# A change to a kernel

A Trainium2 kernel in Tile. Each change is traced through the code before it is run; then its result is given, and at the end why.

## The reference

~~~python
import numpy as np
import jax
import jax.numpy as jnp
def _softmax(x, axis=-1):
    return jax.nn.softmax(x, axis=axis)
def _gelu(x):
    return jax.nn.gelu(x, approximate=True)
def _silu(x):
    return jax.nn.silu(x)
def _sigmoid(x):
    return jax.nn.sigmoid(x)
def _layernorm(x, axis=-1, eps=1e-05):
    m = jnp.mean(x, axis=axis, keepdims=True)
    v = jnp.var(x, axis=axis, keepdims=True)
    return (x - m) / jnp.sqrt(v + eps)
def _scatter_add(tgt, idx, src, axis=0):
    return tgt.at[idx].add(src)
def _segment_sum(src, seg, n):
    return jax.ops.segment_sum(src, seg, n)
kernel_name = 'mk_gnn_ffn_d1_gnn_r8_3a3d5f'
def setup_inputs(seed: int=0):
    np.random.seed(seed)
    _w = jnp.asarray
    def _rec_inputs():
        import jax
        import jax.numpy as jnp
        _gk = jax.random.key(seed)
        x = -0.0003713 + 1 * jax.random.normal(jax.random.fold_in(_gk, 1), (6250, 256), jnp.float32)
        _s = jax.random.randint(jax.random.fold_in(_gk, 2), (50000,), 0, 6250, jnp.int32)
        _d = jax.random.randint(jax.random.fold_in(_gk, 3), (50000,), 0, 6250, jnp.int32)
        _loop = jnp.arange(6250, dtype=jnp.int32)
        src = jnp.concatenate([_s, _d, _loop])
        dst = jnp.concatenate([_d, _s, _loop])
        _o = jnp.argsort(dst, stable=True)
        src = src[_o]
        dst = dst[_o]
        return (x, src, dst)
    x, src, dst = _rec_inputs()
    def _L0_gnn_setup():
        import jax, jax.numpy as jnp
        import numpy as np
        N_NODES = 6250
        N_EDGES = 200000
        IN_FEATS = 256
        N_HIDDEN = 256
        key = jax.random.key(seed)
        k1, k2, k3, k4 = jax.random.split(key, 4)
        features = jax.random.normal(k1, (N_NODES, IN_FEATS), dtype=jnp.float32)
        edge_src = jax.random.randint(k2, (N_EDGES,), 0, N_NODES, dtype=jnp.int32)
        edge_dst = jax.random.randint(k3, (N_EDGES,), 0, N_NODES, dtype=jnp.int32)
        W = jax.random.normal(k4, (IN_FEATS, N_HIDDEN), dtype=jnp.float32) * (1.0 / np.sqrt(IN_FEATS))
        b = jnp.zeros((N_HIDDEN,), dtype=jnp.float32)
        return {'features': features, 'edge_src': edge_src, 'edge_dst': edge_dst, 'W': W, 'b': b}
    _L0_gnn_all = _L0_gnn_setup()
    _L0_gnn_in = {k: v for k, v in _L0_gnn_all.items() if k in ('W', 'b')}
    del _L0_gnn_all
    def _L0_ffn_setup():
        import jax, jax.numpy as jnp
        import numpy as np
        TOP_K = 2
        LN_EPS = 1e-05
        key = jax.random.key(seed)
        ks = jax.random.split(key, 8)
        B, S, D, E, H = (16, 1024, 256, 8, 1024)
        x = jax.random.normal(ks[0], (B, S, D), dtype=jnp.float32)
        Wr = jax.random.normal(ks[1], (D, E), dtype=jnp.float32) * 0.1
        br = jnp.zeros((E,), dtype=jnp.float32)
        ln_g = jnp.ones((E, D), dtype=jnp.float32)
        ln_b = jnp.zeros((E, D), dtype=jnp.float32)
        W1 = jax.random.normal(ks[2], (E, D, H), dtype=jnp.float32) * (1.0 / np.sqrt(D))
        b1 = jnp.zeros((E, H), dtype=jnp.float32)
        W2 = jax.random.normal(ks[3], (E, H, D), dtype=jnp.float32) * (1.0 / np.sqrt(H))
        b2 = jnp.zeros((E, D), dtype=jnp.float32)
        return {'x': x, 'Wr': Wr, 'br': br, 'ln_g': ln_g, 'ln_b': ln_b, 'W1': W1, 'b1': b1, 'W2': W2, 'b2': b2}
    _L0_ffn_all = _L0_ffn_setup()
    _L0_ffn_in = {k: v for k, v in _L0_ffn_all.items() if k in ('Wr', 'br', 'ln_g', 'ln_b', 'W1', 'b1', 'W2', 'b2')}
    del _L0_ffn_all
    return {'x': x, 'src': src, 'dst': dst, 'L0_gnn_W': _L0_gnn_in['W'], 'L0_gnn_b': _L0_gnn_in['b'], 'L0_ffn_Wr': _L0_ffn_in['Wr'], 'L0_ffn_br': _L0_ffn_in['br'], 'L0_ffn_ln_g': _L0_ffn_in['ln_g'], 'L0_ffn_ln_b': _L0_ffn_in['ln_b'], 'L0_ffn_W1': _L0_ffn_in['W1'], 'L0_ffn_b1': _L0_ffn_in['b1'], 'L0_ffn_W2': _L0_ffn_in['W2'], 'L0_ffn_b2': _L0_ffn_in['b2']}
def reference(x, src, dst, L0_gnn_W, L0_gnn_b, L0_ffn_Wr, L0_ffn_br, L0_ffn_ln_g, L0_ffn_ln_b, L0_ffn_W1, L0_ffn_b1, L0_ffn_W2, L0_ffn_b2):
    import jax
    import jax.numpy as jnp
    def _L0_gnn_ref(features, edge_src, edge_dst, W, b):
        import jax, jax.numpy as jnp
        import numpy as np
        N_NODES = 6250
        N_EDGES = 200000
        IN_FEATS = 256
        N_HIDDEN = 256
        ones = jnp.ones(edge_src.shape[0], dtype=features.dtype)
        out_deg = jax.ops.segment_sum(ones, edge_src, num_segments=N_NODES)
        in_deg = jax.ops.segment_sum(ones, edge_dst, num_segments=N_NODES)
        norm_src = jax.lax.rsqrt(jnp.maximum(out_deg, 1.0))
        norm_dst = jax.lax.rsqrt(jnp.maximum(in_deg, 1.0))
        xw = features @ W
        msg = xw[edge_src] * norm_src[edge_src][:, None]
        agg = jax.ops.segment_sum(msg, edge_dst, num_segments=N_NODES)
        h = agg * norm_dst[:, None] + b
        return jax.nn.relu(h)
    def _L0_ffn_ref(x, Wr, br, ln_g, ln_b, W1, b1, W2, b2):
        import jax, jax.numpy as jnp
        import numpy as np
        TOP_K = 2
        LN_EPS = 1e-05
        B, S, D = x.shape
        N = B * S
        xt = x.reshape(N, D)
        logits = xt @ Wr + br
        probs = jax.nn.softmax(logits, axis=-1)
        top_p, top_idx = jax.lax.top_k(probs, TOP_K)
        weights = top_p / top_p.sum(axis=-1, keepdims=True)
        mu = xt.mean(axis=-1, keepdims=True)
        var = ((xt - mu) ** 2).mean(axis=-1, keepdims=True)
        xn = (xt - mu) * jax.lax.rsqrt(var + LN_EPS)
        xe = xn[None, :, :] * ln_g[:, None, :] + ln_b[:, None, :]
        h = jax.nn.gelu(jnp.einsum('end,edh->enh', xe, W1) + b1[:, None, :], approximate=False)
        y = jnp.einsum('enh,ehd->end', h, W2) + b2[:, None, :]
        y_tok = jnp.transpose(y, (1, 0, 2))
        sel = jnp.take_along_axis(y_tok, top_idx[:, :, None], axis=1)
        out = (weights[:, :, None] * sel).sum(axis=1)
        return out.reshape(B, S, D)
    x = x + _L0_gnn_ref(_layernorm(x, axis=-1), src, dst, L0_gnn_W, L0_gnn_b)
    x = x + _L0_ffn_ref(_layernorm(x, axis=-1)[None], L0_ffn_Wr, L0_ffn_br, L0_ffn_ln_g, L0_ffn_ln_b, L0_ffn_W1, L0_ffn_b1, L0_ffn_W2, L0_ffn_b2)[0]
    return x
_drawn_inputs = setup_inputs
def setup_inputs(seed=0):
    import zlib
    import numpy as np
    out = dict(_drawn_inputs(seed))
    spreads = {'L0_gnn_b': (0.0, 0.1),
     'L0_ffn_br': (0.0, 0.1),
     'L0_ffn_ln_g': (1.0, 0.2),
     'L0_ffn_ln_b': (0.0, 0.1),
     'L0_ffn_b1': (0.0, 0.1),
     'L0_ffn_b2': (0.0, 0.1)}
    factors = {}
    for name, (base, spread) in spreads.items():
        noise = np.random.default_rng([zlib.crc32(name.encode()), seed]).standard_normal(out[name].shape)
        drawn = base * np.exp(spread * noise) if base else spread * noise
        out[name] = jnp.asarray(drawn.astype(out[name].dtype))
    for name, factor in factors.items():
        out[name] = (out[name] * factor).astype(out[name].dtype)
    return out
~~~

## The kernel

This version passes the check below. Parts that the changes do not touch are left out, as marked.

~~~python
from contextlib import ExitStack
from functools import partial
import concourse.bass as bass
import concourse.tile as tile
from concourse import mybir
from concourse._compat import with_exitstack
from concourse.masks import make_identity
F32 = mybir.dt.float32
BF16 = mybir.dt.bfloat16
I32 = mybir.dt.int32
AF = mybir.ActivationFunctionType
ALU = mybir.AluOpType
AX = mybir.AxisListType
PSUM = bass.MemoryType.PSUM
DRAM = bass.MemoryType.DRAM
P = 128
EPS = 1e-5
@with_exitstack
def gnn_then_moe(
    ctx: ExitStack,
    tc: tile.TileContext,
    x: bass.AP,
    src: bass.AP,
    dst: bass.AP,
    gnn_w: bass.AP,
    gnn_b: bass.AP,
    wr: bass.AP,
    br: bass.AP,
    wcat: bass.AP,
    out: bass.AP,
):
    nc = tc.nc
    N, D = x.shape
    NE = src.shape[0]
    E = wr.shape[1]
    KD = D // P
    WROW = wcat.shape[1]
    H = (WROW - 2 * KD - D) * P // (KD * P + D + 1)
    HC = H // P
    NT = -(-N // P)
    NPAD = NT * P
    LASTROWS = N - (NT - 1) * P
    GT = 7
    NG = NT // GT
    assert NT % GT == 0
    FULL = NE // P
    REST = NE - FULL * P
    NCH = FULL + (1 if REST else 0)
    CE = 14
    HALF = CE // 2
    BE = CE * P
    NBE = -(-NE // BE)
    LASTE = NE - (NBE - 1) * BE
    LASTC = -(-LASTE // P)
    NCOL = NBE * CE
    assert NBE <= P
    WIN = P
    NOWHERE = -1000000
    GC = 32
    LO = P
    NHI = NT
    NCP = -(-NCH // GC) * GC
    MW = D + 4
    NMSG = 42
    LEAD = 12
    BEHIND = 10
    TB = 256
    SB = TB // P
    NB = (2 * N + E * (TB - 1)) // TB
    GS = (5, 5, 5, 4, 4, 4, 4, 4, 4, 3, 3, 2, 2)
    assert sum(GS) == NT
    GMAX = max(GS)
    STEPN = BE * N / NE
    STEPN = int(STEPN * 16) / 16
    SLACK = 48.0
    CLOSE = []
    for t in range(NT):
        CLOSE.append(min(NBE - 1, max(0, -int(-((t + 1) * P + SLACK) // STEPN) - 1)))
    CLOSE[NT - 1] = NBE - 1
    for t in range(NT):
        for b in range(CLOSE[t] + 1, NBE):
            assert STEPN * b - SLACK >= (t + 1) * P or t == NT - 1
    SEGN, OVER = 1024, 256
    RING = SEGN + OVER
    NSEG = max(1, -(-(NPAD - OVER) // SEGN))
    def seg(b):
        return min(NSEG - 1, int(max(0.0, STEPN * b - SLACK) // SEGN))
    for t in range(NT):
        assert 0 <= t * P - SEGN * seg(CLOSE[t]) <= RING - P
    STEPS = []
    for g in range(len(GS) - 1):
        n = P * sum(GS[: g + 1])
        full = (2 * n - E * TB // 2 + TB // 4) / TB - 2 * (1 - n / N) - 0.25
        if 2 * n > E * TB * 5 / 4 - 1:
            full = max(full, E - 2)
        STEPS.append(max(0, int(full)) - sum(STEPS) if n > E * P else 0)
    n = P * sum(GS[:-1])
    SURE = min(sum(STEPS), max(0, (2 * n - E * (TB - 1)) // TB))
    STEPS.append(NB - SURE)
    LIKELY = -(-(2 * N + E * TB // 2) // TB) + 1 - sum(STEPS[:-1])
    PARTS = (LIKELY, 3, STEPS[-1] - LIKELY - 3)
    assert min(PARTS) > 0
    MMAX = max(STEPS)
    CAPR = -(-N // TB) * TB + TB
    BLANK = E * CAPR
    GONE = BLANK + TB
    NXS = GONE + 2 * P
    XW = D + 4
    OW2 = KD * H
    OB1 = OW2 + HC * D
    OG = OB1 + HC
    OB = OG + KD
    OB2 = OB + KD
    assert WROW == OB2 + D
    dram = ctx.enter_context(tc.tile_pool(name="dram", bufs=1, space=DRAM))
    const = ctx.enter_context(tc.tile_pool(name="const", bufs=1))
    route = ctx.enter_context(tc.tile_pool(name="route", bufs=1))
    ytab = dram.tile([NPAD, D], F32, name="ytab")
    ptab = dram.tile([NPAD, 3 * D], BF16, name="ptab")
    stray = dram.tile([NPAD + P, MW], F32, name="stray")
    strayT = dram.tile([P, KD + 1, NPAD], F32, name="strayT")
    xs = dram.tile([NXS, XW], F32, name="xs")
    ys = dram.tile([sum(STEPS[:-1]), P, SB, D], F32, name="ys")
    wr_sb = const.tile([P, KD, E], F32, name="wr_sb")
    gw_sb = const.tile([P, KD, D], F32, name="gw_sb")
    gb_sb = const.tile([P, D], F32, name="gb_sb")
    br_sb = const.tile([P, E], F32, name="br_sb")
    split = LASTROWS // 32 * 32
    msgp = ctx.enter_context(tc.tile_pool(name="msg", bufs=1))
    msgs = msgp.tile([P, NMSG * MW], F32, name="msgs")
    msg = [msgs[:, i * MW : (i + 1) * MW] for i in range(NMSG)]
    NPART = 3
    PW = NPART * D
    PWB = PW + 12
    NMSB = NMSG * MW * 2 // PWB
    msb = [msgs[:].bitcast(BF16)[:, i * PWB : (i + 1) * PWB] for i in range(NMSB)]
    SWITCH = 12 * CE
    assert SWITCH % NMSG == 0 and NMSB > LEAD + 2
    assert NMSG <= NCH - 1 and NMSG <= 2 * GC
    edges = ctx.enter_context(tc.tile_pool(name="edges", bufs=1))
    srcT = edges.tile([P, NCOL], I32, name="srcT")
    relT = edges.tile([P, NCOL], F32, name="relT")
    win_i = edges.tile([1, NBE], I32, name="win_i")
    iota_w = edges.tile([P, WIN], F32, name="iota_w")
    def rsqrt(pool, v, n, tag, eps=None):
        if eps is not None:
            w = pool.tile([P, n], F32, tag=tag + "_w", name=tag + "_w")
            nc.vector.tensor_scalar(w, v, eps, None, op0=ALU.add)
            v = w
        half = pool.tile([P, n], I32, tag=tag + "_i", name=tag + "_i")
        nc.vector.tensor_scalar(half, v.bitcast(I32), 1, None, op0=ALU.logical_shift_right)
        guess = pool.tile([P, n], I32, tag=tag + "_g", name=tag + "_g")
        nc.vector.tensor_scalar(guess, half, -1.0, 1597463007.0, op0=ALU.mult, op1=ALU.add)
        y = guess.bitcast(F32)
        a = pool.tile([P, n], F32, tag=tag + "_a", name=tag + "_a")
        r = pool.tile([P, n], F32, tag=tag + "_r", name=tag + "_r")
        hv = pool.tile([P, n], F32, tag=tag + "_h", name=tag + "_h")
        nc.vector.tensor_scalar(hv, v, -0.5, None, op0=ALU.mult)
        for _ in range(3):
            if n == 1:
                nc.vector.scalar_tensor_tensor(a, y, hv, y, op0=ALU.mult, op1=ALU.mult)
            else:
                nc.vector.tensor_tensor(a, y, y, ALU.mult)
                nc.vector.tensor_tensor(a, a, hv, ALU.mult)
            nc.vector.scalar_tensor_tensor(r, a, 1.5, y, op0=ALU.add, op1=ALU.mult)
            y = r
        return r
    early_stack = ExitStack()
    early = early_stack.enter_context(tc.tile_pool(name="early", bufs=1))
    xres = early.tile([P, NT, D], F32, name="xres")
    in_rows = {n: early.tile([NBE, BE], I32, name=f"{n}_rows") for n in ("src", "dst")}
    s_f, dst_f = (in_rows[n][:].bitcast(F32) for n in ("src", "dst"))
    inside = s_f
    flag_i = early.tile([1, 1], I32, name="flag_i")
    starts = list(range(0, NCP, GC))
    with tc.manual_schedule(), tc.tile_pool(
        name="hl", bufs=1
    ) as hl, tc.tile_pool(
        name="rows", bufs=1
    ) as rows, tc.tile_pool(
        name="s1o", bufs=2
    ) as s1o, tc.tile_pool(
        name="rowsp", bufs=2, space=PSUM
    ) as rowsp, tc.tile_pool(
        name="s1h", bufs=1, space=PSUM
    ) as s1h:
        flat = hl.tile([P, NCP], I32, name="src_flat")
        lo = hl.tile([P, NCP], BF16, name="src_lo")
        hi = hl.tile([P, NCP], BF16, name="src_hi")
        iota_lo = hl.tile([P, LO, GC], BF16, name="iota_lo")
        iota_hi = hl.tile([P, NHI, GC], BF16, name="iota_hi")
        zeros = const.tile([P, SB * XW], F32, name="zeros")
        if FULL < NCP:
            nc.vector.memset(flat[:, FULL:NCP], NPAD - 1)
        low = (NBE - 1) // 32 * 32
        nc.vector.memset(in_rows["src"][low:, :], 0)
        nc.vector.memset(in_rows["dst"][low:, :], NOWHERE)
        nc.vector.memset(xres[:, NT - 1, :], 0.0)
        nc.vector.memset(zeros, 0.0)
        first_i = rows.tile([NMSG, P], I32, name="first_i")
        nc.scalar.dma_start(first_i, src[: NMSG * P].rearrange("(c p) -> c p", p=P))
        nc.sync.dma_start(flat[:, :FULL], src[: FULL * P].rearrange("(p c) -> p c", p=P))
        if REST:
            nc.sync.dma_start(
                flat[:REST, FULL:NCH], src[FULL * P :].rearrange("(p c) -> p c", c=1)
            )
        for name, v in (("src", src), ("dst", dst)):
            for b0, b1 in ((0, 48), (48, NBE - 1)):
                nc.scalar.dma_start(
                    in_rows[name][b0:b1, :],
                    v[b0 * BE : b1 * BE].rearrange("(p c) -> p c", c=BE),
                )
            nc.scalar.dma_start(
                in_rows[name][NBE - 1 : NBE, :LASTE],
                v[(NBE - 1) * BE :].rearrange("(p c) -> p c", p=1),
            )
        for g in range(NG):
            t0, t1 = g * GT, min((g + 1) * GT, NT - 1)
            nc.sync.dma_start(
                xres[:, t0:t1, :],
                x[t0 * P : t1 * P, :].rearrange("(t p) d -> p t d", p=P),
            )
        for r0, r1 in ((0, split), (split, LASTROWS)):
            nc.sync.dma_start(
                xres[r0:r1, NT - 1, :], x[(NT - 1) * P + r0 : (NT - 1) * P + r1, :]
            )
        nc.sync.dma_start(gw_sb, gnn_w.rearrange("(k p) d -> p k d", p=P))
        nc.sync.dma_start(wr_sb, wr.rearrange("(k p) e -> p k e", p=P))
        nc.sync.dma_start(
            gb_sb, bass.AP(tensor=gnn_b.tensor, offset=gnn_b.offset, ap=[[0, P], [1, D]])
        )
        nc.sync.dma_start(
            br_sb, bass.AP(tensor=br.tensor, offset=br.offset, ap=[[0, P], [1, E]])
        )
        nc.sync.dma_start(
            xs[BLANK : BLANK + TB, :].rearrange("(p s) d -> p (s d)", p=P), zeros
        )
        sflat = strayT.rearrange("p k n -> p (k n)")
        whole = (KD + 1) * NPAD // 512 * 512
        nc.sync.dma_start(
            sflat[:, :whole].rearrange("p (a c) -> p a c", c=512),
            zeros[:, None, :512].to_broadcast([P, whole // 512, 512]),
        )
        if whole < (KD + 1) * NPAD:
            nc.sync.dma_start(sflat[:, whole:], zeros[:, : (KD + 1) * NPAD - whole])
        def steps_of(v, pattern, base=0, by=0):
            nc.gpsimd.iota(v, pattern=pattern, base=base, channel_multiplier=by,
                           allow_small_or_imprecise_dtypes=True)
        steps_of(iota_hi, [[1, NHI], [0, GC]])
        steps_of(iota_lo, [[1, LO], [0, GC]])
        ident = const.tile([P, P], F32, name="ident")
        make_identity(nc, ident)
        pcol = const.tile([P, 1], F32, name="pcol")
        steps_of(pcol, [[0, 1]], 0, 1)
        steps_of(iota_w, [[1, WIN]])
        for i in range(NMSG):
            nc.gpsimd.memset(msg[i][:, D : D + 1], 1.0)
        after = const.tile([P, P], F32, name="after")
        nc.gpsimd.memset(after, 1.0)
        nc.gpsimd.affine_select(
            out=after, in_=after, compare_op=ALU.is_gt, fill=0.0, base=0,
            pattern=[[1, P]], channel_multiplier=-1,
        )
        ones = const.tile([P, P], F32, name="ones")
        nc.gpsimd.memset(ones, 1.0)
        tok1 = const.tile([P, NT], F32, name="tok1")
        steps_of(tok1, [[P, NT]], 1, 1)
        order = const.tile([P, E], F32, name="order")
        steps_of(order, [[-1, E]], E)
        first_row = const.tile([P, E], F32, name="first_row")
        steps_of(first_row, [[CAPR, E]])
        step_no = const.tile([P, MMAX], F32, name="step_no")
        steps_of(step_no, [[1, MMAX]])
        first_f = rows.tile([NMSG, P], F32, name="first_f")
        nc.scalar.copy(first_f, first_i)
        ptF = rowsp.tile([P, 4, P], F32, tag="ptE", name="ptF")
        nc.tensor.transpose(ptF[:, 0, :NMSG], first_f, ident[:NMSG, :NMSG])
        firstT = rows.tile([P, NMSG], I32, name="firstT")
# ... lines 279 to 286 left out
        def digits(v, lo, hi, n):
            for op, by, to in ((ALU.bitwise_and, LO - 1, lo), (ALU.logical_shift_right, 7, hi)):
                part = rows.tile([P, NCP], I32, tag="part", name="part")[:, :n]
                nc.vector.tensor_scalar(part, v, by, None, op0=op)
                nc.vector.tensor_copy(to, part)
        digits(flat, lo, hi, NCP)
        hist = s1h.tile([P, NT], F32, name="hist")
        chunks = iter(starts)
        def counts(m):
            for _, c0 in zip(range(m), chunks):
                oh_hi = s1o.tile([P, NHI, GC], BF16, tag="oh_hi", name="oh_hi")
# ... lines 298 to 301 left out
                oh_lo = s1o.tile([P, LO, GC], BF16, tag="oh_lo", name="oh_lo")
# ... lines 303 to 312 left out
        sums = rows.tile([P, NT], F32, name="sums")
        mean_n = rows.tile([P, NT], F32, name="mean_n")
        sqs = rows.tile([P, NT], F32, name="sqs")
        junk = rows.tile([P, D], F32, name="junk")
        srcP = srcT.rearrange("p (b j) -> p j b", j=CE)
        relP = relT.rearrange("p (b j) -> p j b", j=CE)
        def turn(v, to, j0):
            m = min(4, CE - j0)
            pt = rowsp.tile([P, 4, P], F32, tag="ptE", name="ptE")
            for j in range(j0, j0 + m):
                nc.tensor.transpose(
                    pt[:, j - j0, :NBE], v[:, j * P : (j + 1) * P], ident[:NBE, :NBE]
                )
            nc.scalar.copy(to[:, j0 : j0 + m, :], pt[:, :m, :NBE])
        counts(5)
        ident_b = rows.tile([P, P], BF16, name="ident_b")
        nc.vector.tensor_copy(ident_b, ident)
        lo_e = rows.tile([P, NMSG], BF16, name="lo_e")
        hi_e = rows.tile([P, NMSG], BF16, name="hi_e")
        digits(firstT, lo_e, hi_e, NMSG)
        loT = rows.tile([P, NMSG, P], BF16, name="loT")
        ohe_hi = rows.tile([P, NMSG, NHI], BF16, name="ohe_hi")
        for c0 in range(0, NMSG, GC):
            n = min(GC, NMSG - c0)
            oh_lo = s1o.tile([P, LO, GC], BF16, tag="oh_lo", name="oh_lo")
# ... lines 338 to 345 left out
            for d0 in range(0, n, 4):
                m = min(4, n - d0)
                ptb = rowsp.tile([P, 4, P], BF16, tag="ptB", name="ptB")
# ... lines 349 to 352 left out
        late = rows.tile([NBE, 1], F32, name="late")
# ... lines 354 to 356 left out
        base = rows.tile([NBE, 1], F32, name="base")
# ... lines 358 to 363 left out
        top = rows.tile([NBE, 1], F32, name="top")
# ... lines 365 to 367 left out
        w_f = rows.tile([NBE, 1], F32, name="w_f")
        nc.vector.tensor_tensor(w_f, dst_f[:, 0:1], top, ALU.min)
        nc.vector.tensor_tensor(w_f, w_f, base, ALU.max)
        rel = rows.tile([NBE, BE], F32, name="rel")
# ... lines 372 to 377 left out
        win_f = rows.tile([NBE, 1], F32, name="win_f")
# ... lines 379 to 387 left out
        for n, one in enumerate(turns):
# ... lines 389 to 393 left out
            if n == 5:
                wrow = rowsp.tile([1, P], F32, tag="wrow", bufs=1, name="wrow")
                nc.tensor.transpose(wrow[:, :NBE], win_f, ident[:NBE, :NBE])
                within = rows.tile([NBE, 1], F32, name="within")
# ... lines 398 to 404 left out
                total = rowsp.tile([P, 1], F32, tag="total", bufs=1, name="total")
                nc.tensor.matmul(total, ones[:NBE, :], within, start=True, stop=True)
        nc.vector.tensor_copy(win_i, wrow[:, :NBE])
        flag_f = rows.tile([1, 1], F32, name="flag_f")
# ... lines 409 to 412 left out
        dump_xs = const.tile([P, 2], F32, name="dump_xs")
        dump_out = const.tile([P, 2], F32, name="dump_out")
        valid = const.tile([P, 1], F32, name="valid")
# ... lines 416 to 426 left out
        deg = rows.tile([P, NT], F32, name="deg")
        nc.vector.tensor_scalar(deg, hist, 1.0, None, op0=ALU.max)
        both = rows.tile([P, 2, NT], F32, name="both")
# ... lines 430 to 432 left out
        rest = rows.tile([P, 2, NT], F32, name="rest")
        parts = [rows.tile([P, 2, NT], BF16, name=f"part{q}") for q in range(3)]
# ... lines 435 to 457 left out
        PK = 5
        per_edge = rows.tile([P, NMSG, 2], F32, name="per_edge")
        for c0 in range(0, NMSG, PK):
            n = min(PK, NMSG - c0)
            pk = rowsp.tile([P, 4, P], F32, tag="ptE", name="pk").rearrange("p a b -> p (a b)")[
# ... lines 463 to 469 left out
            prod = rows.tile([P, PK, 2, NT], F32, tag="prod", name="prod", bufs=2)
# ... lines 471 to 485 left out
    with tc.If(n_stray > 0):
        with tc.tile_pool(name="sl", bufs=1) as sl, tc.tile_pool(
            name="slp", bufs=1, space=PSUM
        ) as slp:
            before = sl.tile([P, P], F32, name="before")
# ... lines 491 to 495 left out
            dump = sl.tile([P, 1], F32, name="dump")
# ... lines 497 to 502 left out
            mine = sl.tile([P, NCOL], F32, name="mine")
# ... lines 504 to 513 left out
            for j in range(CE):
                ptm = slp.tile([P, P], F32, tag="ptm", name="ptm")
# ... lines 516 to 519 left out
            whole_row = sl.tile([P, MW], F32, name="whole_row")
            nc.vector.memset(whole_row[:, D:], 1.0)
            with tc.For_i(0, NCOL, 1) as c:
                scol = sl.tile([P, 1], I32, name="scol")
                nc.vector.tensor_copy(scol, srcT[:, bass.ds(c, 1)])
                dcol = sl.tile([P, 1], F32, name="dcol")
                nc.vector.tensor_copy(dcol, mine[:, bass.ds(c, 1)])
                raw = sl.tile([P, D], F32, name="raw")
# ... lines 528 to 532 left out
                dT = slp.tile([P, P], F32, name="dT")
                nc.tensor.transpose(dT, dcol.to_broadcast([P, P]), ident)
                same = sl.tile([P, P], F32, name="same")
# ... lines 536 to 538 left out
                earlier = sl.tile([P, P], F32, name="earlier")
                dup = sl.tile([P, 1], F32, name="dup")
# ... lines 541 to 544 left out
                first = sl.tile([P, 1], F32, name="first")
                nc.vector.tensor_scalar(first, dup, 0.0, None, op0=ALU.is_equal)
                keep = sl.tile([P, 1], F32, name="keep")
# ... lines 548 to 550 left out
                to = sl.tile([P, 1], F32, name="to")
                nc.vector.tensor_tensor(to, dcol, dump, ALU.subtract)
                nc.vector.tensor_tensor(to, to, keep, ALU.mult)
                to_i = sl.tile([P, 1], I32, name="to_i")
                nc.vector.tensor_tensor(to_i, to, dump, ALU.add)
                ps = slp.tile([P, MW], F32, name="ps")
                nc.tensor.matmul(ps, same, whole_row, start=True, stop=True)
                sums = sl.tile([P, MW], F32, name="sums")
# ... lines 559 to 564 left out
            for t in range(NT):
                back = sl.tile([P, MW], F32, tag="back", name="back")
                nc.sync.dma_start(back, stray[t * P : (t + 1) * P, :])
                ptb = slp.tile([P, KD + 1, P], F32, tag="ptb", name="ptb")
# ... lines 569 to 573 left out
                turned = sl.tile([P, KD + 1, P], F32, tag="turned", name="turned")
# ... lines 575 to 577 left out
    ringp = ctx.enter_context(tc.tile_pool(name="ring", bufs=2))
    selp = ctx.enter_context(tc.tile_pool(name="sel", bufs=3))
    s3 = ctx.enter_context(tc.tile_pool(name="s3", bufs=2))
    r = ctx.enter_context(tc.tile_pool(name="r", bufs=1))
    fin = ctx.enter_context(tc.tile_pool(name="fin", bufs=2))
    fw = ctx.enter_context(tc.tile_pool(name="fw", bufs=2))
    fh = ctx.enter_context(tc.tile_pool(name="fh", bufs=1))
    mps = ctx.enter_context(tc.tile_pool(name="mps", bufs=2, space=PSUM))
    misc = ctx.enter_context(tc.tile_pool(name="misc", bufs=2, space=PSUM))
    ftp = ctx.enter_context(tc.tile_pool(name="ftp", bufs=1, space=PSUM))
    fhp = ctx.enter_context(tc.tile_pool(name="fhp", bufs=2, space=PSUM))
    fyp = ctx.enter_context(tc.tile_pool(name="fyp", bufs=1, space=PSUM))
    cv_stack = ExitStack()
    cv = cv_stack.enter_context(tc.tile_pool(name="cv", bufs=2))
# ... lines 592 to 598 left out
    cnt = [route.tile([P, E], F32, name=f"cnt{i}") for i in range(2)]
    gone_to = [route.tile([P, E], F32, name=f"gone_to{i}") for i in range(2)]
    left_i = route.tile([1, 1], I32, name="left_i")
    to_all = route.tile([P, SB * (sum(STEPS) + 1)], I32, name="to_all")
# ... lines 603 to 608 left out
    def register(engine, ap, top):
        _, (v,) = nc.values_load_multi_w_load_instructions(
            ap, engines=(engine,), min_val=0, max_val=top,
            skip_runtime_bounds_check_because="made from counts that stay in range",
            bass_reorder=False,
        )
        return v
    def psum():
        return misc.tile([P, 512], F32, tag="misc", name="misc")
    ring = {}
    def open_segment(s):
        v = ring[s] = ringp.tile([P, KD + 1, RING], F32, tag="ring", name="ring")
        n0 = SEGN * s + (OVER if s else 0)
        n1 = min(NPAD, SEGN * s + RING)
        nc.sync.dma_start(v[:, :, n0 - SEGN * s : n1 - SEGN * s], strayT[:, :, n0:n1])
    def finish(b, pm):
        s = seg(b)
        ag = s3.tile([P, D + 1], F32, tag="ag", name="ag")
# ... lines 627 to 652 left out
    def fetch_x(t):
        v = x_of[t] = s3.tile([P, D], F32, tag="x2", name="x2", bufs=17)
        if t < NT - 1:
            nc.sync.dma_start(v, x[t * P : (t + 1) * P, :])
        else:
            nc.vector.memset(v, 0.0)
            for r0, r1 in ((0, split), (split, LASTROWS)):
                nc.sync.dma_start(v[r0:r1, :], x[t * P + r0 : t * P + r1, :])
    def tile_sums(t, sums, c0):
        g, i = place[t]
        if i == 0:
            held[g] = s3.tile([P, GMAX, 2], F32, tag="mv1", name="mv1")
# ... lines 665 to 675 left out
        deg = s3.tile([P, 1], F32, tag="deg", name="deg")
        nc.vector.tensor_scalar(deg, pw[:, D : D + 1], 1.0, None, op0=ALU.max)
        nd = rsqrt(s3, deg, 1, "nd")
        h = s3.tile([P, D], F32, tag="h", name="h")
# ... lines 680 to 685 left out
        st = s3.tile([P, 6], F32, tag="bnst", name="bnst")
# ... lines 687 to 700 left out
    def running(bufs, first, n):
        a, d, i = first, 1, 0
        while d < n:
            b = bufs[i % 2]
            nc.vector.tensor_copy(b[:, :d], a[:, :d])
            nc.vector.tensor_tensor(b[:, d:n], a[:, d:n], a[:, : n - d], ALU.add)
            a, d, i = b, 2 * d, i + 1
        return a
    def route_group(g, t0, mv1):
# ... lines 710 to 715 left out
        rowt = s3.tile([P, GMAX, XW], F32, tag="rowt", name="rowt")
        mv2 = s3.tile([P, GMAX, 2], F32, tag="mv2", name="mv2")
        logits = r.tile([P, GMAX, E], F32, tag="logits", name="logits")[:, :n, :]
        turned = {}
        for q in range(n + 2):
            if q < n:
# ... lines 722 to 725 left out
                st = s3.tile([P, 6], F32, tag="bnst", name="bnst")
# ... lines 727 to 739 left out
            if 0 <= q - 1 < n:
# ... lines 741 to 744 left out
                turned[i] = s3.tile([P, KD, P], F32, tag="xtT", name="xtT", bufs=3)
# ... lines 746 to 748 left out
        shift = s3.tile([P, GMAX], F32, tag="shift", name="shift")[:, :n]
# ... lines 750 to 752 left out
        def lane(v):
            return v[:, :, None].to_broadcast([P, n, E])
        def small(name, w):
            return r.tile([P, w], F32, tag=f"{name}{w}", name=name)
        def wide(name, w=n):
            return r.tile([P, w, E], F32, tag=f"{name}{w}", name=name)
# ... lines 759 to 839 left out
        pos_i = s3.tile([P, 2 * GMAX], I32, tag="pos_i", name="pos_i")
        nc.vector.tensor_copy(pos_i[:, : 2 * n], pos)
        def send(s, i):
            j = s * n + i
            sc = nc.gpsimd.indirect_dma_start(
                out=xs,
                out_offset=bass.IndirectOffsetOnAxis(ap=pos_i[:, j : j + 1], axis=0),
                in_=rowt[:, i, :], in_offset=None,
            )
            for o in scatters + reads + fills:
                tc.declare_no_dep(sc.ins, o.ins, reason="rows of other tokens")
            scatters.append(sc)
        fills = []
        if last_group:
# ... lines 854 to 858 left out
            end_i = r.tile([1, E], I32, name="end_i")
# ... lines 860 to 879 left out
        fb_i = r.tile([P, E], I32, tag="fb_i", name="fb_i")
# ... lines 881 to 884 left out
        fb_j = r.tile([P, E], I32, tag="fb_j", name="fb_j")
# ... lines 886 to 915 left out
        code = s3.tile([P, MMAX], F32, tag="code", name="code", bufs=4)
# ... lines 917 to 935 left out
        row_i = s3.tile([1, MMAX], I32, tag="row_i", name="row_i", bufs=4)
# ... lines 937 to 941 left out
        wrow_i = s3.tile([1, MMAX], I32, tag="wrow_i", name="wrow_i", bufs=4)
# ... lines 943 to 952 left out
    def add_up(rows, to, pair):
        ad = nc.gpsimd.indirect_dma_start(
            out=out, out_offset=bass.IndirectOffsetOnAxis(ap=to, axis=0),
            in_=rows, in_offset=None, compute_op=ALU.add,
        )
        for o in pair:
            tc.declare_no_dep(ad.ins, o.ins, reason="a token is once in a block")
        pair.append(ad)
        adds.append(ad)
    def take_back(m):
        while len(back) < m and taken[0] < len(kept):
            n, to_i = kept[taken[0]]
            rows = [msg[(NCK + SB * taken[0] + s) % NMSG] for s in range(SB)]
            for s in range(SB):
                nc.sync.dma_start(rows[s][:, :D], ys[n, :, s, :])
            back.append((rows, to_i))
            taken[0] += 1
    def add_back():
        if back:
            rows, to_i = back.pop(0)
            pair = []
            for s in range(SB):
                add_up(rows[s][:, :D], to_i[:, s : s + 1], pair)
    taken = [0]
    def expert_steps(todo, forever):
        def load(batch, i):
            g, code, row_i, wrow_i = batch
            rv = register(mybir.EngineType.SP, row_i[0:1, i : i + 1], BLANK)
            xin = fin.tile([P, SB, XW], F32, tag="xin", name="xin")
            reads.append(nc.sync.dma_start(
                xin, xs[bass.ds(rv, TB), :].rearrange("(s p) d -> p s d", p=P)
            ))
            wv = register(mybir.EngineType.SP, wrow_i[0:1, i : i + 1], (E - 1) * P)
            w = wgt[0].tile([P, WROW], F32, tag="w", name="w")
            nc.sync.dma_start(w, wcat[bass.ds(wv, P), :])
            return w, xin, code[:, i : i + 1]
        def turn_in(step):
            w, xin, code = step
            pt = ftp.tile([P, KD, TB], F32, tag="ptf", name="ptf")
# ... lines 992 to 996 left out
            xeT = fw.tile([P, KD, TB], F32, tag="xeT", name="xeT")
# ... lines 998 to 1002 left out
            to = fin.tile([P, SB], F32, tag="to", name="to")
            nc.vector.scalar_tensor_tensor(
                to, xin[:, :, D], 0.0, dump_out, op0=ALU.is_equal, op1=ALU.mult
            )
            to_i = to_all[:, SB * counted[0] : SB * (counted[0] + 1)]
            counted[0] += 1
            nc.vector.scalar_tensor_tensor(
                to_i, xin[:, :, D], -1.0, to, op0=ALU.add, op1=ALU.add
            )
            gate = fin.tile([P, SB], F32, tag="gate", name="gate")
            is1 = fin.tile([P, SB], F32, tag="is1", name="is1")
            nc.vector.tensor_tensor(gate, xin[:, :, D + 1], xin[:, :, D + 2], ALU.subtract)
            nc.vector.scalar_tensor_tensor(
                is1, xin[:, :, D + 3], code, gate, op0=ALU.is_equal, op1=ALU.mult,
            )
            nc.vector.tensor_tensor(gate, is1, xin[:, :, D + 2], ALU.add)
            return w, xeT, to_i, gate
        def put_by():
            while stores:
                yo, to_i = stores.pop(0)
                n = len(kept)
                nc.sync.dma_start(ys[n], yo)
                kept.append((n, to_i))
        ahead = None
        while True:
            if ahead is None:
                put_by()
                while forever and not todo:
                    yield None
                if not todo:
                    return
                ahead = load(*todo.pop(0))
                yield 0.0, XIN_WAIT[0]
                ahead = turn_in(ahead)
                yield 1.0, 1
            w, xeT, to_i, gate = ahead
            ahead = load(*todo.pop(0)) if todo else None
            hT = fh.tile([P, HC, TB], F32, tag="hT", name="hT")
            for c0 in range(0, HC, 2):
                ph = fhp.tile([P, 2, TB], F32, tag="ph", name="ph")
                for c in (c0, c0 + 1):
                    for k in range(KD):
                        nc.tensor.matmul(
                            ph[:, c - c0, :], w[:, k * H + c * P : k * H + (c + 1) * P],
                            xeT[:, k, :], start=(k == 0), stop=(k == KD - 1),
                        )
                    if c == c0:
                        yield 0.88, 0
                if c0 == 2:
                    put_by()
                for c in (c0, c0 + 1):
                    nc.scalar.activation(
                        hT[:, c, :], ph[:, c - c0, :], AF.Gelu,
                        bias=w[:, OB1 + c : OB1 + c + 1],
                    )
                yield 0.88, 0
                if ahead is None and todo and c0 < HC // 2:
                    ahead = load(*todo.pop(0))
            py = fyp.tile([P, SB, D], F32, tag="py", name="py")
            for s in range(SB):
                for c in range(HC):
                    nc.tensor.matmul(
                        py[:, s, :], hT[:, c, s * P : (s + 1) * P],
                        w[:, OW2 + c * D : OW2 + (c + 1) * D],
                        start=(c == 0), stop=(c == HC - 1),
                    )
                    if c % 2:
                        yield 0.88, 0
                if s == 0 and ahead is not None:
                    ahead = turn_in(ahead)
                    yield 1.0, 0
            yb = fin.tile([P, SB, D], F32, tag="yb", name="yb", bufs=1)
            nc.vector.tensor_tensor(
                yb, py, w[:, None, OB2 : OB2 + D].to_broadcast([P, SB, D]), ALU.add
            )
            yo = fin.tile([P, SB, D], F32, tag="yo", name="yo", bufs=3)
            for s in range(SB):
                nc.vector.tensor_scalar(
                    yo[:, s, :], yb[:, s, :], gate[:, s : s + 1], None, op0=ALU.mult
                )
            done[0] += 1
            if deferring[0] and done[0] % 3 == 0:
                stores.append((yo, to_i))
            else:
                pair = []
                sums_out.extend(
                    (now[0] + BEHIND, partial(add_up, yo[:, s, :], to_i[:, s : s + 1], pair))
                    for s in range(SB)
                )
    now = [0]
    XIN_WAIT = [8]
    CHUNKS = [(b, j) for b in range(NBE) for j in range(CE if b < NBE - 1 else LASTC)]
    NCK = len(CHUNKS)
    first_of = {b: i for i, (b, j) in enumerate(CHUNKS) if j == 0}
    end_of = [first_of[b + 1] if b + 1 < NBE else NCK for b in range(NBE)]
    closing = {b: [t for t in range(NT) if CLOSE[t] == b] for b in range(NBE)}
    expect = [
        end_of[CLOSE[sum(GS[: g + 1]) - 1]] + 3 * GS[g] + LEAD + 16 for g in range(len(GS))
    ]
    oh_of = {}
    def gather(i):
        b, j = CHUNKS[i]
        c = b * CE + j
        if i < SWITCH:
            to, table = msg[i % NMSG][:, :D], ytab
        else:
            to, table = msb[(i - SWITCH) % NMSB][:, :PW], ptab
            if i < SWITCH + NMSB:
                nc.vector.memset(msb[i - SWITCH][:, PW : PW + 1], 1.0)
        nc.gpsimd.indirect_dma_start(
            out=to, out_offset=None, in_=table,
            in_offset=bass.IndirectOffsetOnAxis(ap=srcT[:, c : c + 1], axis=0),
        )
    def split_table():
        CV = 2
        def load(t0):
            m = min(CV, NT - t0)
            y = cv.tile([P, CV, D], F32, tag="y", name="y")
            nc.sync.dma_start(
                y[:, :m, :], ytab[t0 * P : (t0 + m) * P, :].rearrange("(t p) d -> p t d", p=P)
            )
            return m, y
        ahead = load(0)
        yield
        for t0 in range(0, NT, CV):
            m, y = ahead
            if t0 + CV < NT:
                ahead = load(t0 + CV)
            part = cv.tile([P, CV, NPART, D], BF16, tag="part", name="part")
            left = cv.tile([P, CV, D], F32, tag="left", name="left")
            nc.scalar.copy(part[:, :m, 0, :], y[:, :m, :])
            yield
            nc.vector.tensor_tensor(left[:, :m, :], y[:, :m, :], part[:, :m, 0, :], ALU.subtract)
            yield
            nc.scalar.copy(part[:, :m, 1, :], left[:, :m, :])
            yield
            nc.vector.tensor_tensor(
                part[:, :m, 2, :], left[:, :m, :], part[:, :m, 1, :], ALU.subtract
            )
            nc.sync.dma_start(
                ptab[t0 * P : (t0 + m) * P, :].rearrange("(t p) c -> p t c", p=P),
                part[:, :m].rearrange("p t q d -> p t (q d)"),
            )
            yield
    def one_hots(b, half):
        n = min(HALF, (CE if b < NBE - 1 else LASTC) - half * HALF)
        if n <= 0:
            return
        c = b * CE + half * HALF
        oh = selp.tile([P, HALF, WIN], F32, tag="oh", name="oh")[:]
        if b * CE >= SWITCH:
            oh = oh.bitcast(BF16)[:, :, :WIN]
        oh_of[b, half] = oh
        nc.vector.tensor_tensor(
            oh[:, :n, :], iota_w[:, None, :].to_broadcast([P, n, WIN]),
            relT[:, c : c + n, None].to_broadcast([P, n, WIN]), ALU.is_equal,
        )
    def run_side(limit):
        spent = 0.0
        while spent < limit:
            able = [t for t in side if t[0] <= now[0]]
            if not able:
                return
            task = min(able, key=lambda t: (t[1], t[0]))
            try:
                cost, wait = next(task[2])
                spent += cost
                task[0] = now[0] + wait
            except StopIteration:
                side.remove(task)
    todo = []
    work = expert_steps(todo, True)
    pace = {"at": 0, "credit": 0.0, "rate": 0.0, "idle": True}
    def run_steps(rate):
        pace["credit"] = min(pace["credit"] + rate, 2.0)
        while pace["credit"] > 0 and pace["at"] <= now[0]:
            took = next(work)
            pace["idle"] = took is None
            if took is None:
                pace["credit"] = 0.0
                return
            pace["credit"] -= took[0]
            pace["at"] = now[0] + took[1]
    splitting = split_table()
    open_segment(0)
    if NSEG > 1:
        open_segment(1)
    one_hots(0, 0)
    pm, later = None, []
    for i, (b, j) in enumerate(CHUNKS):
        now[0] = i
        if i + LEAD < NCK:
            if i + LEAD >= NMSG:
                gather(i + LEAD)
            for waiting in (rows_out, sums_out):
                if waiting and waiting[0][0] <= i:
                    waiting.pop(0)[1]()
                    break
        else:
            pool_stack.close()
            deferring[0] = False
            for _, one in rows_out + sums_out:
                one()
            rows_out.clear()
            sums_out.clear()
            take_back(4)
            if i in (NCK - 6, NCK - 12):
                add_back()
        if j == 0:
            pm = mps.tile([P, D + 1], F32, tag="pm", name="pm")
            for t in sum((closing.get(v, []) for v in ((0, 1, 2) if b == 0 else (b + 2,))), []):
                fetch_x(t)
        half = j // HALF
        oh, first, last = oh_of[b, half][:, j % HALF, :], j == 0, i + 1 == end_of[b]
        if i < SWITCH:
            nc.tensor.matmul(pm, oh, msg[i % NMSG][:, : D + 1], start=first, stop=last)
        else:
            part = msb[(i - SWITCH) % NMSB]
            nc.tensor.matmul(pm, oh, part[:, PW - D : PW + 1], start=first, stop=False)
            nc.tensor.matmul(pm[:, :D], oh, part[:, D : PW - D], start=False, stop=False)
            nc.tensor.matmul(pm[:, :D], oh, part[:, :D], start=False, stop=last)
        if splitting and i >= 20 and next(splitting, True):
            splitting = None
            cv_stack.close()
            wgt.append(ctx.enter_context(tc.tile_pool(name="wgt", bufs=2)))
            assert i < SWITCH - LEAD - 2
        if j % HALF == 0:
            nb, nh = (b, 1) if half == 0 else (b + 1, 0)
            if nb < NBE:
                one_hots(nb, nh)
        if i + 1 == end_of[b]:
            side.append([i + 1, 0, finish(b, pm)])
            if b + 1 < NBE and seg(b + 1) > seg(b) and seg(b + 1) + 1 < NSEG:
                later.append((i + CE, seg(b + 1) + 1))
        if later and later[0][0] <= i:
            open_segment(later.pop(0)[1])
        run_side(1.2)
        if batches:
            batch = batches.pop(0)
            g = batch[0]
            assert g < len(GS) - 1
            todo.extend((batch, n) for n in range(STEPS[g]))
            pace["rate"] = min(1.3, 15.5 * len(todo) / max(20, expect[g + 1] - i))
        run_steps(pace["rate"])
    pool_stack.close()
    XIN_WAIT[0] = 2
    final, beat = None, 0
    while side or todo or batches or not pace["idle"]:
        now[0] += 1
        run_side(1.2)
        if batches:
            batch = batches.pop(0)
            if batch[0] == len(GS) - 1:
                final = batch
                todo.extend((batch, n) for n in range(PARTS[0]))
            else:
                todo.extend((batch, n) for n in range(STEPS[batch[0]]))
        run_steps(0.9)
        for _, one in rows_out + sums_out:
            one()
        rows_out.clear()
        sums_out.clear()
        beat += 1
        take_back(4)
        if beat % 16 == 8:
            add_back()
    while back or taken[0] < len(kept):
        take_back(4)
        add_back()
    def last_steps(first, m):
        rest = [(final, n) for n in range(first, first + m)]
        for _ in expert_steps(rest, False):
            for _, one in sums_out:
                one()
            sums_out.clear()
        for _, one in sums_out:
            one()
        sums_out.clear()
    n_left = nc.values_load(left_i[0:1, 0:1], min_val=0, max_val=NB)
    with tc.If(n_left > PARTS[0]):
        last_steps(PARTS[0], PARTS[1])
        with tc.If(n_left > PARTS[0] + PARTS[1]):
            last_steps(PARTS[0] + PARTS[1], PARTS[2])
def _per_partition(a, np):
    e, n = a.shape
    return a.reshape(e, n // P, P).transpose(0, 2, 1)
def kernel(**inputs):
    import numpy as np
    import concourse.bacc as bacc
    from concourse.bass_utils import run_bass_kernel_spmd
    inp = {k: np.asarray(v) for k, v in inputs.items()}
    w1, w2 = inp["L0_ffn_W1"], inp["L0_ffn_W2"]
    E, D, H = w1.shape
    wcat = np.concatenate(
        [
            w1.reshape(E, D // P, P, H).transpose(0, 2, 1, 3).reshape(E, P, -1),
            w2.reshape(E, H // P, P, D).transpose(0, 2, 1, 3).reshape(E, P, -1),
            _per_partition(inp["L0_ffn_b1"], np),
            _per_partition(inp["L0_ffn_ln_g"], np),
            _per_partition(inp["L0_ffn_ln_b"], np),
            np.broadcast_to(inp["L0_ffn_b2"][:, None, :], (E, P, D)),
        ],
        axis=2,
    ).reshape(E * P, -1)
    feeds = {
        "x": inp["x"],
        "src": inp["src"],
        "dst": inp["dst"],
        "gnn_w": inp["L0_gnn_W"],
        "gnn_b": inp["L0_gnn_b"],
        "wr": inp["L0_ffn_Wr"],
        "br": inp["L0_ffn_br"],
        "wcat": wcat,
    }
    nc = bacc.Bacc("TRN2", target_bir_lowering=False, num_devices=1)
    arrays, args = {}, []
    for name, a in feeds.items():
        a = np.ascontiguousarray(a)
        arrays[f"in_{name}"] = a
        args.append(
            nc.dram_tensor(f"in_{name}", a.shape, mybir.dt.from_np(a.dtype), kind="ExternalInput").ap()
        )
    n, d = inp["x"].shape
    args.append(nc.dram_tensor("out_x", (n + 2 * P, d), F32, kind="ExternalOutput").ap())
    with tile.TileContext(nc) as tc:
        gnn_then_moe(tc, *args)
    res = run_bass_kernel_spmd(nc, [arrays], core_ids=[0])
    return res.results[0]["out_x"][:n]
~~~

## The check

Each version is built for the chip and then run in the instruction-level simulator with its race detector on. The run must end, and the outputs must be finite and agree with the reference within bounds. A version can fail by a data race, a semaphore race, a deadlock, NaN or inf, wrong values, a read of memory that it has not written, or a refusal by the build. The simulator fills memory that was never written with NaN and refuses most reads of bytes that still belong to an earlier tile. Tile gives a tile its slot at its first write; tiles of one tag take their slots in the order in which the code first writes them, while other ready work may be reordered; a deadlock over slots is found when the kernel is built. The race detector takes semaphore waits and drains, with what follows from them, as order. Queue order serves between TensorE's matmuls and transposes, except in the row-tile case below; on another engine it does not order a compute instruction's write after an earlier compute instruction's read, whatever the distance. It also counts as data races, when nothing orders them, two engines on one PSUM bank and 32-partition quadrant, reads included; two matmuls from different row tiles of one tiling mode into one bank and quadrant; and two Pool instructions in which different Q7 cores both read or both write the same 16 partitions, the cores being counted from each operand's start partition. A wait on an engine's compute instruction covers its earlier compute instructions. Most reads of SBUF or PSUM bytes last written under another tensor's name are refused, padding included.

## Change 1, to the kernel above

~~~diff
--- before.py
+++ after.py
@@ -62,7 +62,7 @@
     NCP = -(-NCH // GC) * GC
     MW = D + 4
     NMSG = 42
-    LEAD = 12
+    LEAD = 24
     BEHIND = 10
     TB = 256
     SB = TB // P
@@ -1205,8 +1205,9 @@
                 one()
             rows_out.clear()
             sums_out.clear()
-            take_back(4)
-            if i in (NCK - 6, NCK - 12):
+            if i >= NCK - 12:
+                take_back(4)
+            if i in (NCK - 4, NCK - 8):
                 add_back()
         if j == 0:
             pm = mps.tile([P, D + 1], F32, tag="pm", name="pm")
~~~

### Trace

1. Hunks in order.
 - `LEAD = 24` (was 12) moves the issue point of each gather into `msg`/`msb` (views of `msgs`). It also alters two printed asserts, `expect`, and the start of the tail branch.
 - In the tail, `take_back(4)` runs only from `i >= NCK - 12`.
 - `add_back()` moves to `i in (NCK - 4, NCK - 8)`. No tile, shape or PSUM bank is new.

2. Constants. NE = 106250, BE = 1792, NBE = 60, LASTE = 522, LASTC = 5, so NCK = 59*14 + 5 = 831. MW = 260, PWB = 780, NMSB = 42*260*2//780 = 28, SWITCH = 168. `NMSB > LEAD + 2` reads 28 > 26 and holds. `split_table` yields 1 + 25*4 = 101 times from i = 20, so it ends at i = 121. `assert i < SWITCH - LEAD - 2` then reads 121 < 142.

3. Does an fp32 gather overwrite an unread slot? `if i + LEAD >= NMSG` first holds at i = 18: chunk 42 goes into msg[0], whose chunk 0 matmul stands 18 trips earlier. In general chunk i+24 replaces chunk i-18, already traced. Chunks 24 to 41 belong to the 42 prepared earlier, as before. Tile sees the reader first and makes the WAR wait.

4. Does the change of layout collide? Chunk 168 is gathered at i = 144, and fp32 gathers end with chunk 167 at i = 143. msb[k] spans bytes 1560k to 1560k+1560, thus msg slots up to about 1.5k+1. For k = 0 it covers msg[0] and half of msg[1], last read as chunks 126 and 127. For k = 13 it covers bytes 20280 to 21840, msg[19] and msg[20], chunks 145 and 146, against a gather at i = 157. For k = 27 it covers msg[40] and msg[41], chunks 166 and 167, against i = 171. Every old reader precedes the new write.

5. The ones column: `memset(msb[i - SWITCH][:, PW : PW + 1], 1.0)` tests the chunk number, so it still runs for chunks 168 to 195 before each first read. `:PW` of a later gather leaves it intact.

6. Steady bf16 ring: chunk i+24 takes the slot of chunk i-4. At i = 400 chunk 424 writes msb[256 % 28 = 4], last used by chunk 396, whose three matmuls were issued at trip 396. Four trips of margin remain. A late matmul only delays the Pool queue; the wait points backwards in program order, so no cycle arises.

7. Is `ptab` complete at the first bf16 gather? Its last store is traced before i = 121 and the first read at i = 144; Tile orders this DRAM RAW. The Trainium skill's DMA page says only the completion semaphore orders two DMAs, and Tile supplies that wait.

8. Tail: the else branch now starts at i = 807, all gathers having been issued by i = 806. Without the new test, `take_back` would start at i = 807 on msg[33] to msg[40], bytes 34320 to 42640, i.e. msb[22] to msb[27]. Chunks 807 to 811 occupy msb[23] to msb[27] and are unread then. The test `i >= NCK - 12` puts the first load at i = 819, where the unread chunks 819 to 830 are in msb[7] to msb[18]. Disjoint.

9. After `add_back` at 823, the refill at 824 takes msg[41] and msg[0], touching msb[27] and msb[0] (chunks 811 and 812, consumed). After 827 it takes msg[1] and msg[2], msb[0] and msb[1] (chunks 812 and 813, consumed). Later cycling happens after the loop with at most four pairs live.

10. `pool_stack.close()` and `deferring[0] = False` come 12 trips earlier. The close still follows the last gather; where it is filled is not printed. Fewer results are deferred, and `ys` and `kept` only shrink. Flushing `rows_out` and `sums_out` sooner issues sends and adds sooner, with `yo` released sooner.

11. `expect` grows by 12, so `pace["rate"]` may fall slightly. Does `todo` then hold too many `code`/`row_i` tiles (bufs=4)? The rate is recomputed from `len(todo)` for each batch, so backlog raises it; about one group stays outstanding. The lines filling `rows_out` and `batches` are left out, and any use of LEAD there is unseen.

12. The first expert load needs `wgt`, opened at 121. STEPS[0] is 0 (640 rows < 1024), and group 1 closes its last tile, the tenth of all, far later.

13. No fault follows from the printed lines. The riskiest access is the `take_back` load into `msgs` while chunks are unread; `if i >= NCK - 12:` closes it. The forecast is a pass, with residual risk in unseen timing lines.

Verdict before the run: it passes the check (chance of passing: 86 in 100).

### Result

The version passed the check. It also gave the right result on a Trainium2 chip.

## Why change 1 passed

A near version produced NaN or inf:

~~~text
NonfiniteError: msgs_76 has 55 nan elements, 0.16719357976653695%
~~~

From that version to this one:

~~~diff
--- before.py
+++ after.py
@@ -1206,6 +1206,7 @@
             rows_out.clear()
             sums_out.clear()
-            take_back(4)
-            if i in (NCK - 6, NCK - 12):
+            if i >= NCK - 12:
+                take_back(4)
+            if i in (NCK - 4, NCK - 8):
                 add_back()
         if j == 0:
~~~

The easiest place to break is the tail. With `LEAD = 24`, the else branch starts at i = 807, while chunks 807 to 830 are gathered into `msb` but not yet read. `take_back` loads fp32 rows into `msg[(NCK + SB * taken[0] + s) % NMSG]`. The first four pairs take msg[33] to msg[40], bytes 34320 to 42640 of `msgs`, which overlap msb[22] to msb[27]. Chunks 807 to 811 lie in msb[23] to msb[27].

`if i >= NCK - 12:` holds the loads until i = 819. The unread chunks are then 819 to 830 in msb[7] to msb[18], bytes 10920 to 29640, so nothing live is hit.

The near version lacked that line. Its loads were traced before the matmul of the same trip, so in program order the matmul read fp32 rows as bf16. Some halves then decode as NaN. The message names `msgs_76`, and 55 elements at 0.16719...% give 32896 = 128 * 257, the shape of `part[:, PW - D : PW + 1]`. The likely reader is such a matmul on chunks 807 to 810.

The rule comes from the code: two views share bytes, and Tile's ordering keeps program order but cannot restore overwritten rows. With `LEAD = 12`, the branch itself began at i = 819, which protected the same lines.

The trace in hindsight. Step 8 decided the case: it derived the near version's overlap, msb[23] to msb[27] at i = 807, and the line that removes it. Step 9's refills also recount: at 824 the unread chunks lie in msb[12] to msb[18], at 828 in msb[16] to msb[18], away from msb[27], msb[0] and msb[1]. The near run's NaN fits deferred results waiting in `kept` by i = 811, the last trip whose chunk those loads can hit. Steps 10 and 11 rested on left-out lines for `rows_out`, `batches` and the pool's contents, and "about one group stays outstanding" was an estimate; the pass settles that no failure followed for this input.

To carry over. When a prefetch distance also decides when a tail branch starts, recount in bytes which prefetched slots are still unread at the new start, under every view that reuses the buffer.
